# A change to a kernel

A Trainium2 kernel in raw Bass. Each change is traced through the code before it is run; then its result is given, and at the end why.

## The inputs

From the reference program:

~~~python
kernel_name = 'mk_xattn_ffn_d1_seqx_r2_861f9f'
~~~

The reference program's inputs, by name, type and shape:

~~~text
x: float32 [2, 2048, 512]
ctx_1024: float32 [2, 77, 512]
L0_xattn_Wq: float32 [512, 512]
L0_xattn_bq: float32 [512]
L0_xattn_Wk: float32 [512, 512]
L0_xattn_bk: float32 [512]
L0_xattn_Wv: float32 [512, 512]
L0_xattn_bv: float32 [512]
L0_xattn_Wo: float32 [512, 512]
L0_xattn_bo: float32 [512]
L0_ffn_w_gate: float32 [1408, 512]
L0_ffn_w_up: float32 [1408, 512]
L0_ffn_w_down: float32 [512, 1408]
~~~

## The kernel

This version passes the check below. Parts that the changes do not touch are left out, as marked.

~~~python
from contextlib import ExitStack
import concourse.bass as bass
from concourse import mybir
F32 = mybir.dt.float32
F32R = mybir.dt.float32r
BF16 = mybir.dt.bfloat16
I16 = mybir.dt.int16
ACT = mybir.ActivationFunctionType
ALU = mybir.AluOpType
AX = mybir.AxisListType
P = 128
B, SEQ, E = 2, 2048, 512
CTX = 77
HEADS, HD = 16, 32
FF = 1408
EC = E // P
FC = FF // P
T = B * SEQ // P
# ... lines 19 to 26 left out
HALF_ROWS = HALF_HEADS * CTX
PV_CHUNKS = -(-HALF_ROWS // P)
VW = HD + 1
def pv_chunk(k):
    lo, hi = k * P, min((k + 1) * P, HALF_ROWS)
    return hi - lo, lo // CTX, (hi - 1) // CTX
PLACED = sum(pv_chunk(k)[2] - pv_chunk(k)[1] + 1 for k in range(PV_CHUNKS))
PV_HEADS = max(pv_chunk(k)[2] - pv_chunk(k)[1] + 1 for k in range(PV_CHUNKS))
BLK = 16
QMAX = 6.0
TINY = 1e-12
TIES_DOWN = 1.0 - 2.0 ** -23
EXP_MASK = 0x7F80
HALF_BIT = 0x0040
ULP_SHIFT = 2.0 ** 22
ULP_FLOOR = 1.5 * ULP_SHIFT
RING = 5
# ... lines 44 to 49 stand in the diff
    return not isinstance(value, int) or value > 0
def bcast(ap, n):
    return ap.unsqueeze(2).to_broadcast([ap.shape[0], ap.shape[1], n])
def blocks(ap):
    return ap.rearrange("p (b k) -> p b k", k=BLK)
class Part:
    def __init__(self, lo=None, hi=None):
        self.cols = slice(lo, hi)
        self.blocks = slice(lo and lo // BLK, hi and hi // BLK)
ALL = Part()
class Quant:
    def __init__(self, ctx, nc, name, n):
        nb = n // BLK
        sb = lambda s, shape, dt=F32: ctx.enter_context(nc.sbuf_tensor(f"{name}_{s}", shape, dt))
        sem = lambda s: ctx.enter_context(nc.semaphore(f"{name}_{s}"))
        self.amax, self.scale = sb("amax", [P, nb]), sb("scale", [P, nb])
        self.inv, self.ninv = sb("inv", [P, nb]), sb("ninv", [P, nb])
        self.z, self.magic = sb("z", [P, n]), sb("magic", [P, n], BF16)
        self.amax_ready, self.scale_ready = sem("amax_ready"), sem("scale_ready")
        self.inv_ready, self.ninv_ready = sem("inv_ready"), sem("ninv_ready")
        self.z_ready, self.shifted_ready = sem("z_ready"), sem("shifted_ready")
        self.magic_ready, self.sum_ready, self.grid_ready = sem("magic_ready"), sem("sum_ready"), sem("grid_ready")
    def block_max(self, v, src, part=ALL):
        v.tensor_reduce(self.amax[:, part.blocks], blocks(src[:, part.cols]), AX.X, ALU.max,
                        apply_absolute_value=True).then_inc(self.amax_ready, 1)
    def block_scale(self, v, done, factor=1.0 / QMAX, part=ALL):
        v.wait_ge(self.amax_ready, done)
        v.tensor_scalar(self.scale[:, part.blocks], self.amax[:, part.blocks], factor, TINY,
                        ALU.mult, ALU.max).then_inc(self.scale_ready, 1)
    def invert(self, v, done, part=ALL):
        v.wait_ge(self.scale_ready, done)
        v.reciprocal(self.inv[:, part.blocks], self.scale[:, part.blocks]).then_inc(self.inv_ready, 1)
    def negate(self, v, done, factor=1.0, part=ALL):
        v.wait_ge(self.inv_ready, done)
        v.tensor_scalar(self.ninv[:, part.blocks], self.inv[:, part.blocks], factor, -TIES_DOWN,
                        ALU.mult, ALU.mult).then_inc(self.ninv_ready, 1)
    def divide(self, v, done, src, part=ALL):
        v.wait_ge(self.ninv_ready, done)
        v.tensor_tensor(blocks(self.z[:, part.cols]), blocks(src[:, part.cols]), bcast(self.ninv[:, part.blocks], BLK),
                        ALU.mult).then_inc(self.z_ready, 1)
    def shift(self, s, done, part=ALL):
        s.wait_ge(self.z_ready, done)
        s.activation(self.magic[:, part.cols], self.z[:, part.cols], ACT.Copy, scale=ULP_SHIFT).then_inc(self.shifted_ready, 1)
    def make_magic(self, v, done, part=ALL):
        v.wait_ge(self.shifted_ready, done)
        magic = self.magic[:, part.cols].bitcast(I16)
        v.tensor_scalar(magic, magic, EXP_MASK, HALF_BIT, ALU.bitwise_and, ALU.bitwise_or).then_inc(self.magic_ready, 1)
    def add_magic(self, v, done, part=ALL):
        v.wait_ge(self.magic_ready, done)
        v.scalar_tensor_tensor(out=self.z[:, part.cols], in0=self.magic[:, part.cols], scalar=ULP_FLOOR,
                               in1=self.z[:, part.cols], op0=ALU.max, op1=ALU.add).then_inc(self.sum_ready, 1)
    def take_magic(self, v, done, part=ALL):
        v.wait_ge(self.sum_ready, done)
        v.scalar_tensor_tensor(out=self.z[:, part.cols], in0=self.magic[:, part.cols], scalar=ULP_FLOOR,
                               in1=self.z[:, part.cols], op0=ALU.max, op1=ALU.subtract).then_inc(self.grid_ready, 1)
    def rescale(self, v, done, out, part=ALL):
        v.wait_ge(self.grid_ready, done)
        return v.tensor_tensor(blocks(out[:, part.cols]), blocks(self.z[:, part.cols]),
                               bcast(self.scale[:, part.blocks], BLK), ALU.mult)
# ... lines 109 to 116 left out
class Shared:
    def __init__(self, ctx, nc):
        sb = lambda name, shape, dt=F32: ctx.enter_context(nc.sbuf_tensor(name, shape, dt))
        self.ident = sb("ident", [P, P])
        self.half_neg, self.eps = sb("half_neg", [P, 1]), sb("eps", [P, 1])
        self.minus_one, self.over_qmax = sb("minus_one", [P, 1]), sb("over_qmax", [P, 1])
        self.wguh, self.wgul = sb("wguh", [P, EC, 2 * FF], F32R), sb("wgul", [P, EC, 2 * FF], F32R)
        self.xin = sb("xin", [P, RING, E])
# ... lines 125 to 129 left out
        self.x1_stored, self.wd_stored = ctx.enter_context(nc.semaphore("x1_stored")), ctx.enter_context(nc.semaphore("wd_stored"))
GU_PIECES = 2 * FC
PIECES = GU_PIECES + FC
class FfnInput:
    def __init__(self, ctx, nc, k):
        sb = lambda name, shape: ctx.enter_context(nc.sbuf_tensor(name, shape, F32))
        sem = lambda name: ctx.enter_context(nc.semaphore(name))
# ... lines 137 to 140 left out
        self.x1_loaded = sem("f_x1_loaded")
        self.stats_ready, self.mv_ready, self.nmean_ready = sem("f_stats_ready"), sem("f_mv_ready"), sem("nmean_ready")
        self.veps_ready, self.rstd_ready, self.rstd_q_ready = sem("f_veps_ready"), sem("f_rstd_ready"), sem("rstd_q_ready")
        self.xc_ready, self.xq_ready = sem("xc_ready"), sem("xq_ready")
        self.xqT_done, self.xqh_ready, self.xql_ready = sem("xqT_done"), sem("xqh_ready"), sem("xql_ready")
    def x1(self, t):
        return self.k.xin[:, (t + T) % RING, :]
    def load(self, sp, t, src):
        if reached(t):
            sp.wait_ge(self.x1_loaded, 16 * t)
        sp.dma_start(self.x1(t), src).then_inc(self.x1_loaded, 16)
# ... lines 152 to 157 left out
    def scalars(self, pool, t):
        pool.wait_ge(self.mv_ready, t + 1)
        pool.tensor_tensor(self.nmean[:], self.mv[:, 0:1], self.k.minus_one[:], ALU.mult).then_inc(self.nmean_ready, 1)
        pool.tensor_tensor(self.veps[:], self.mv[:, 1:2], self.k.eps[:], ALU.add).then_inc(self.veps_ready, 1)
        pool.wait_ge(self.veps_ready, t + 1)
        if reached(t):
            pool.wait_ge(self.quant.ninv_ready, PIECES + t)
        pool.tensor_tensor(self.rstd[:], self.veps[:], self.k.half_neg[:], ALU.pow).then_inc(self.rstd_ready, 1)
        pool.wait_ge(self.rstd_ready, t + 1)
        pool.tensor_tensor(self.rstd_q[:], self.rstd[:], self.k.over_qmax[:], ALU.mult).then_inc(self.rstd_q_ready, 1)
    def centre(self, act, t):
# ... lines 169 to 172 left out
        act.activation(self.k.xn[:], self.x1(t), ACT.Identity, bias=self.nmean[:, 0:1], scale=1.0).then_inc(self.xc_ready, 1)
    def block_max(self, dve, t):
        dve.wait_ge(self.xc_ready, t + 1)
        self.quant.block_max(dve, self.k.xn[:])
    def invert(self, dve, t):
        dve.wait_ge(self.rstd_q_ready, t + 1)
        self.quant.block_scale(dve, PIECES + t + 1, factor=self.rstd_q[:, 0:1])
        self.quant.invert(dve, PIECES + t + 1)
    def divide(self, dve, t):
        self.quant.negate(dve, PIECES + t + 1, factor=self.rstd[:, 0:1])
        self.quant.divide(dve, PIECES + t + 1, self.k.xn[:])
    def rescale(self, dve, t):
        if reached(t):
            dve.wait_ge(self.xqT_done, t)
        self.quant.rescale(dve, PIECES + t + 1, self.k.w_q[:]).then_inc(self.xq_ready, 1)
    def transpose(self, pe, t):
        pe.wait_ge(self.xq_ready, t + 1)
        if reached(t):
            pe.wait_ge(self.xql_ready, t)
        for c in range(EC):
            last = pe.transpose(self.k.xn_ps[:, c * P:(c + 1) * P], self.k.w_q[:, c * P:(c + 1) * P], self.k.ident[:])
        last.then_inc(self.xqT_done, 1)
    def high(self, act, t):
        act.wait_ge(self.xqT_done, t + 1)
        act.activation(self.k.xnh[:].rearrange("p c k -> p (c k)"), self.k.xn_ps[:], ACT.Copy).then_inc(self.xqh_ready, 1)
    def low(self, dve, t):
        dve.wait_ge(self.xqh_ready, t + 1)
        dve.tensor_tensor(self.k.xnl[:].rearrange("p c k -> p (c k)"), self.k.xn_ps[:],
                          self.k.xnh[:].rearrange("p c k -> p (c k)").bitcast(F32), ALU.subtract).then_inc(self.xql_ready, 1)
def attention(nc, k, f, x, ctx_in, Wq, bq, Wk, bk, Wv, bv, Wo, bo, w_gate, w_up, w_down, x1_dram, wd_dram):
    with ExitStack() as ctx:
        sb = lambda name, shape, dt=F32: ctx.enter_context(nc.sbuf_tensor(name, shape, dt))
        ps = lambda name, shape: ctx.enter_context(nc.psum_tensor(name, shape, F32))
        sem = lambda name: ctx.enter_context(nc.semaphore(name))
        TP = 3
        ident = k.ident
# ... lines 209 to 219 left out
        x_loaded, piece_loaded, v_placed = sem("x_loaded"), sem("piece_loaded"), sem("v_placed")
# ... lines 221 to 252 left out
        w_loaded, in_loaded = [sem(f"w_loaded{i}") for i in range(4)], sem("in_loaded")
        ident_zero, ident_ready, const_ready = sem("ident_zero"), sem("ident_ready"), sem("const_ready")
        wt_done, wth_ready, wtl_ready = sem("wt_done"), sem("wth_ready"), sem("wtl_ready")
        small_done, small_ready = sem("small_done"), sem("small_ready")
        k_done, kbd_ready = sem("k_done"), sem("kbd_ready")
        v_done, v_ready = sem("v_done"), sem("v_ready")
        rows_loaded = sem("rows_loaded")
        zeroed, pool_consts = sem("zeroed"), sem("pool_consts")
        stats_ready, mv_ready, veps_ready, rstd_ready, xn_ready = (sem(n) for n in (
            "stats_ready", "mv_ready", "veps_ready", "rstd_ready", "xn_ready"))
        xb_ready = sem("xb_ready")
        xnT_done, xnh_ready, xnl_ready = sem("xnT_done"), sem("xnh_ready"), sem("xnl_ready")
        q_done, q_copied, qT_done, q_ready = sem("q_done"), sem("q_copied"), sem("qT_done"), sem("q_ready")
        s_done, smax_ready, nsmax_ready, probs_ready = (sem(n) for n in ("s_done", "smax_ready", "nsmax_ready", "probs_ready"))
        pT_done, pT_ready = sem("pT_done"), sem("pT_ready")
        pv_done, rsum_ready, att_ready = sem("pv_done"), sem("rsum_ready"), sem("att_ready")
        atT_done, ath_ready, atl_ready = sem("atT_done"), sem("ath_ready"), sem("atl_ready")
        wo_done, x1_ready, x1_stored = sem("wo_done"), sem("x1_ready"), k.x1_stored
        wq_ready, wT_done = sem("wq_ready"), sem("wT_done")
        wh_ready, wl_ready, wd_stored = sem("wh_ready"), sem("wl_ready"), k.wd_stored
        x_t = x.rearrange("b (t p) d -> (b t) p d", p=P)
        x1_t = x1_dram.rearrange("(t p) d -> t p d", p=P)
        LAST = T + 1
        LOOPS = [(4, TB), (TB + 1, GU_PIECES - 2), (GU_PIECES, T - 2)]
        def run(eng, iteration):
            a = 0
            for lo, hi in LOOPS + [(LAST + 1, LAST + 1)]:
                for one in range(a, lo):
                    iteration(one, one + 2)
                if lo < hi:
                    with eng.Fori(lo, hi) as i:
                        iteration(i, i + 2, down=(lo >= GU_PIECES))
                a = hi
# ... lines 286 to 291 left out
        def _(sp):
            def load(t):
                if reached(t):
                    sp.wait_ge(x_loaded, 16 * t)
                sp.dma_start(xin[:, t % RING, :], x_t[t]).then_inc(x_loaded, 16)
            def store(t):
                sp.wait_ge(x1_ready, t + 1)
                if reached(t):
                    sp.wait_ge(x1_stored, 16 * t)
                sp.dma_start(x1_t[t], x1[:, t % 2, :]).then_inc(x1_stored, 16)
            def load_piece(n):
                if n >= 2:
                    sp.wait_ge(wquant.z_ready, n - 1)
                if n >= 1:
                    sp.wait_ge(piece_loaded, 16 * n)
# ... lines 307 to 313 left out
                sp.dma_start(dst, src).then_inc(piece_loaded, 16)
            def store_piece(n):
                c = n - GU_PIECES
                sp.wait_ge(wl_ready, n + 1)
                sp.wait_ge(wh_ready, n + 1)
                if c >= 1:
                    sp.wait_ge(wd_stored, 16 * c)
                sp.dma_start(wd_dram[:, :, c, :], wd_out[:, c % 2].bitcast(F32)).then_inc(wd_stored, 16)
# ... lines 322 to 395 left out
        def _(pe):
# ... lines 397 to 512 left out
            def iteration(a, n, down=None):
                if valid(a):
                    project_q(a)
                if valid(a - 2):
                    transpose_att(a - 2)
                if valid(a - 1):
                    transpose_probs(a - 1)
                if valid(a):
                    transpose_q(a)
                if valid(a + 1):
                    transpose_xn(a + 1)
                if valid(a - 2):
                    project_out(a - 2)
                if valid(a):
                    scores(a)
                if valid(a - 1):
                    probs_v(a - 1)
                if piece(n):
                    transpose_piece(n)
                if first_input(a, 0):
                    pe.wait_ge(wl_ready, PIECES)
                    f.transpose(pe, 0)
# ... lines 535 to 548 left out
        def _(act):
            def att_high(t):
# ... lines 551 to 553 left out
                act.activation(ath[:].rearrange("p c k -> p (c k)"), w_ps[:], ACT.Copy).then_inc(ath_ready, 1)
            def q_copy(t):
# ... lines 556 to 558 left out
                act.activation(q[:], q_ps[:], ACT.Copy).then_inc(q_copied, 1)
            def piece_high(n, down):
# ... lines 561 to 570 left out
                act.activation(dst, xn_ps[:].rearrange("p (c k) -> p c k", k=P), ACT.Copy).then_inc(wh_ready, 1)
            def probs_copy(t):
                if reached(t):
                    act.wait_ge(pv_done, 2 * t)
                for bank in range(S_BANKS):
                    n0, n1 = 4 * bank, min(4 * bank + 4, 2 * PV_CHUNKS)
                    act.wait_ge(pT_done, S_BANKS * t + bank + 1)
                    act.activation(probsT[:, n0:n1, :].rearrange("p c k -> p (c k)"), s_ps[:, bank, 0:(n1 - n0) * P],
                                   ACT.Copy).then_inc(pT_ready, 1)
            def xn_high(t):
# ... lines 581 to 583 left out
                act.activation(xnh[:].rearrange("p c k -> p (c k)"), xn_ps[:], ACT.Copy).then_inc(xnh_ready, 1)
# ... lines 585 to 595 left out
            def iteration(a, n, down=None):
                down = n >= GU_PIECES if isinstance(n, int) else down
                if first_input(a, 0):
                    act.wait_ge(xnT_done, T)
                    f.centre(act, 0)
                if first_input(a, 1):
                    f.centre(act, 1)
                if valid(a):
                    q_copy(a)
                if valid(a - 2):
                    att_high(a - 2)
                if valid(a - 1):
                    probs_copy(a - 1)
                if piece(n):
                    wquant.shift(act, n + 1)
                if first_input(a):
                    wquant.shift(act, PIECES + a - T + 2)
                if valid(a + 1):
                    xn_high(a + 1)
                if valid(a):
                    exps(a)
                if piece(n):
                    piece_high(n, down)
                if first_input(a, 0):
                    act.wait_ge(q_done, T)
                    f.high(act, 0)
            def weight_high(i):
                for n in range(i * EC, (i + 1) * EC):
                    act.wait_ge(wt_done, n + 1)
                    act.activation((wkt, wvt, wqh, woh)[i][:, n % EC, :], tp[:, n % TP, :], ACT.Copy).then_inc(wth_ready, 1)
# ... lines 626 to 636 left out
        def _(dve):
            def att_low(t):
# ... lines 639 to 641 left out
                dve.tensor_tensor(atl[:].rearrange("p c k -> p (c k)"), w_ps[:],
                                  ath[:].rearrange("p c k -> p (c k)").bitcast(F32), ALU.subtract).then_inc(atl_ready, 1)
# ... lines 644 to 648 left out
            def xn_low(t):
                dve.wait_ge(xnh_ready, t + 1)
                dve.tensor_tensor(xnl[:].rearrange("p c k -> p (c k)"), xn_ps[:],
                                  xnh[:].rearrange("p c k -> p (c k)").bitcast(F32), ALU.subtract).then_inc(xnl_ready, 1)
            def residual(t):
                dve.wait_ge(wo_done, t + 1)
                dve.wait_ge(xb_ready, t + 1)
                if reached(t - 1):
                    dve.wait_ge(x1_stored, 16 * (t - 1))
                dve.tensor_tensor(x1[:, t % 2, :], w_ps[:], xin[:, t % RING, :], ALU.add).then_inc(x1_ready, 1)
            def score_max(t):
                if reached(t):
                    dve.wait_ge(probs_ready, S_BANKS * t)
                for bank in range(S_BANKS):
# ... lines 663 to 668 left out
                    dve.tensor_scalar(nsmax[:, h0:h1], smax[:, h0:h1], -SCALE, None, ALU.mult).then_inc(nsmax_ready, 1)
            def normalise_att(t):
                if reached(t):
                    dve.wait_ge(atT_done, t)
                for half in range(2):
# ... lines 674 to 678 left out
                    dve.tensor_tensor(att[:, half * 256:(half + 1) * 256].rearrange("p (h d) -> p h d", d=HD),
                                      o[:, :, 0:HD], bcast(rsum[:, heads], HD), ALU.mult).then_inc(att_ready, 1)
            def norm_stats(t):
                dve.wait_ge(x_loaded, 16 * (t + 1))
                dve.bn_stats(stats[:], xin[:, t % RING, :]).then_inc(stats_ready, 1)
# ... lines 684 to 686 left out
            def norm_apply(t):
# ... lines 688 to 690 left out
                dve.tensor_scalar(xn[:], xin[:, t % RING, :], mv[:, 0:1], rstd[:, 0:1],
                                  ALU.subtract, ALU.mult).then_inc(xn_ready, 1)
            def piece_quantised(n):
                if reached(n):
                    dve.wait_ge(wT_done, n)
                wquant.rescale(dve, n + 1, w_q[:]).then_inc(wq_ready, 1)
            def piece_low(n, down):
                dve.wait_ge(wh_ready, n + 1)
                if down:
                    c = n - GU_PIECES
                    high, low = (wd_out[:, c % 2, i, :].rearrange("p (c k) -> p c k", k=P) for i in range(2))
                else:
                    high, low = (w[:, :, bass.ds(n * P, P)] for w in (k.wguh, k.wgul))
                dve.tensor_tensor(low, xn_ps[:].rearrange("p (c k) -> p c k", k=P), high.bitcast(F32),
                                  ALU.subtract).then_inc(wl_ready, 1)
            def iteration(a, n, down=None):
                down = n >= GU_PIECES if isinstance(n, int) else down
# ... lines 708 to 712 left out
                if first_input(a):
                    f.block_max(dve, u)
                if valid(a - 2):
                    att_low(a - 2)
                if first_input(a):
                    f.invert(dve, u)
                    f.divide(dve, u)
                if piece(n):
                    wquant.block_scale(dve, n + 1)
                    wquant.invert(dve, n + 1)
                    wquant.negate(dve, n + 1)
                    wquant.divide(dve, n + 1, w)
                if valid(a):
                    q_bias(a)
                if piece(n):
                    wquant.make_magic(dve, n + 1)
                    wquant.add_magic(dve, n + 1)
                if first_input(a):
                    wquant.make_magic(dve, PIECES + u + 1)
                    wquant.add_magic(dve, PIECES + u + 1)
                if valid(a + 1):
                    xn_low(a + 1)
                if piece(n):
                    wquant.take_magic(dve, n + 1)
                if first_input(a):
                    wquant.take_magic(dve, PIECES + u + 1)
# ... lines 739 to 742 left out
                if first_input(a):
                    if u == 0:
                        dve.wait_ge(wT_done, PIECES)
                    f.rescale(dve, u)
# ... lines 747 to 750 left out
                elif a - T + 2 in (0, 1):
                    f.norm_stats(dve, a - T + 2)
# ... lines 753 to 756 left out
                if piece(n):
                    piece_low(n, down)
                if first_input(a, 0):
                    f.low(dve, 0)
            def biases():
                dve.wait_ge(ident_ready, 1)
                dve.tensor_copy(ident16[:], ident[:])
# ... lines 764 to 783 left out
                dve.wait_ge(v_done, b + 1)
                dve.tensor_tensor(vext[:, b, :, :, 0:HD].rearrange("s a h d -> s (a h) d"),
                                  vp[0:CTX, b, :].rearrange("s (h d) -> s h d", d=HD),
                                  bv_all[:].rearrange("s (h d) -> s h d", d=HD), ALU.add).then_inc(v_ready, 1)
            def weight_low(i):
                hi, lo = ((wqh, wql), (woh, wol))[i - 2]
                for n in range(i * EC, (i + 1) * EC):
                    dve.wait_ge(wth_ready, n + 1)
                    dve.tensor_tensor(lo[:, n % EC, :], tp[:, n % TP, :], hi[:, n % EC, :].bitcast(F32),
                                      ALU.subtract).then_inc(wtl_ready, 1)
            biases()
            iteration(-2, 0)
            iteration(-1, 1)
            values(0)
            values(1)
            weight_low(2)
# ... lines 800 to 806 stand in the diff
        ident = k.ident
# ... lines 808 to 817 stand in the diff
        hq_ps = ps("hq_ps", [P, 2, 4, P])
        d_ps = ps("d_ps", [P, E])
# ... lines 820 to 840 stand in the diff
                iteration(a)
            with eng.Fori(LOOP_FROM, LOOP_TO) as a:
                iteration(a)
            for a in range(LOOP_TO, LAST + 1):
                iteration(a)
        block = ctx.enter_context(nc.Block())
        @block.sync
        def _(sp):
            def store(t):
                sp.wait_ge(y_ready, t + 1)
# ... lines 851 to 869 stand in the diff
                if c == 0:
                    pe.wait_ge(f.xqh_ready, t + 1)
                    pe.wait_ge(f.xql_ready, t + 1)
                cols = slice(c * GU_N, (c + 1) * GU_N)
                if reached(GU * t + c - 1):
                    pe.wait_ge(silu_ready, GU * t + c - 1)
                split_matmuls(pe, g_ps[:, c % 2, 0:GU_N], [
                    (xqh[:, d, :], xql[:, d, :], k.wguh[:, d, cols], k.wgul[:, d, cols]) for d in range(EC)
                ]).then_inc(gate_done, 1)
            def up(t, c):
                cols = slice(FF + c * GU_N, FF + (c + 1) * GU_N)
                if reached(GU * t + c - 1):
                    pe.wait_ge(hid_ready, GU * t + c - 1)
# ... lines 883 to 931 stand in the diff
            def silu_of_gate(t, c):
                act.wait_ge(gate_done, GU * t + c + 1)
# ... lines 934 to 971 stand in the diff
            def gate_times_up(t, c):
                dve.wait_ge(silu_ready, GU * t + c + 1)
# ... lines 974 to 1071 stand in the diff
    import numpy as _np
    import concourse.bacc as _bacc
    from concourse.bass_utils import run_bass_kernel_spmd as _run
    nc = _bacc.Bacc("TRN2", target_bir_lowering=False, num_devices=1)
    arrays, args = {}, []
    for name in _INS:
        a = _np.ascontiguousarray(inputs[name])
        arrays[f"in_{name}_dram"] = a
        args.append(nc.dram_tensor(f"in_{name}_dram", a.shape, mybir.dt.from_np(a.dtype), kind="ExternalInput").ap())
    args.append(nc.dram_tensor("out_0_dram", (B, SEQ, E), F32, kind="ExternalOutput").ap())
    program(nc, *args)
    r = _run(nc, [arrays], core_ids=[0])
    return r.results[0]["out_0_dram"]
~~~

## The check

Each version is built for the chip and then run in the instruction-level simulator with its race detector on. The run must end, and the outputs must be finite and agree with the reference within bounds. A version can fail by a data race, a semaphore race, a deadlock, NaN or inf, wrong values, a read of memory that it has not written, or a refusal by the build. The simulator fills memory that was never written with NaN and refuses most reads of bytes that still belong to an earlier tile. The race detector takes semaphore waits and drains, with what follows from them, as order. Queue order serves between TensorE's matmuls and transposes, except in the row-tile case below; on another engine it does not order a compute instruction's write after an earlier compute instruction's read, whatever the distance. It also counts as data races, when nothing orders them, two engines on one PSUM bank and 32-partition quadrant, reads included; two matmuls from different row tiles of one tiling mode into one bank and quadrant; and two Pool instructions in which different Q7 cores both read or both write the same 16 partitions, the cores being counted from each operand's start partition. A wait on an engine's compute instruction covers its earlier compute instructions. Most reads of SBUF or PSUM bytes last written under another tensor's name are refused, padding included.

## Change 1, to the kernel above

~~~diff
--- before.py
+++ after.py
@@ -44,6 +44,7 @@
 GU_N = 352
 GU = FF // GU_N
 HQ_GROUPS = [(0, 4), (4, 8), (8, FC)]
+FB = FF // BLK
 def valid(t):
     return not isinstance(t, int) or 0 <= t < T
 def reached(value):
@@ -800,7 +801,7 @@
             weight_low(3)
             keys()
             run(dve, iteration)
-def feed_forward(nc, k, f, x1_dram, wd_dram, out):
+def feed_forward(nc, k, f, x1_dram, wd_dram, st_dram, out):
     with ExitStack() as ctx:
         sb = lambda name, shape, dt=F32: ctx.enter_context(nc.sbuf_tensor(name, shape, dt))
         sem = lambda name: ctx.enter_context(nc.semaphore(name))
@@ -808,10 +809,15 @@
         wd = sb("wd", [P, 2, FC, E], F32R)
         silu = sb("silu", [P, 2, GU_N])
         hid = sb("hid", [P, FF])
-        hidq = sb("hidq", [P, FF])
+        hqf = sb("hqf", [P, FC, P])
         hqh, hql = sb("hqh", [P, FC, P], F32R), sb("hql", [P, FC, P], F32R)
         y = sb("y", [P, 2, E])
         hquant = Quant(ctx, nc, "hquant", FF)
+        hg = sb("hg", [P, FF], BF16)
+        hgt = sb("hgt", [P, FC, P], BF16)
+        scale_cols = sb("scale_cols", [P, FB])
+        scale_rows = sb("scale_rows", [FB, P])
+        scale_wide = sb("scale_wide", [P, FC, P])
         ps = lambda name, shape: ctx.enter_context(nc.psum_tensor(name, shape, F32))
         g_ps = ps("g_ps", [P, 2, 512])
         u_ps = ps("u_ps", [P, 2, 512])
@@ -820,21 +826,23 @@
         wd_loaded = sem("wd_loaded")
         xqh, xql, xquant = k.xnh, k.xnl, k.quant
         gate_done, up_done, silu_ready, hid_ready = (sem(n) for n in ("gate_done", "up_done", "silu_ready", "hid_ready"))
-        hq_ready, hqT_done, hqh_ready, hql_ready = (sem(n) for n in ("hq_ready", "hqT_done", "hqh_ready", "hql_ready"))
+        cols_ready, rows_done, rows_ready = sem("cols_ready"), sem("rows_done"), sem("rows_ready")
+        rows_stored, wide_loaded, hgt_loaded = sem("rows_stored"), sem("wide_loaded"), sem("hgt_loaded")
+        hqf_ready, hqh_ready, hql_ready = sem("hqf_ready"), sem("hqh_ready"), sem("hql_ready")
+        last_ready, lastT_done, lasth_ready, lastl_ready = (sem(n) for n in (
+            "last_ready", "lastT_done", "lasth_ready", "lastl_ready"))
         down_done, y_ready, y_stored = sem("down_done"), sem("y_ready"), sem("y_stored")
         x1_t = x1_dram.rearrange("(t p) d -> t p d", p=P)
         out_t = out.rearrange("b (t p) d -> (b t) p d", p=P)
         NG = len(HQ_GROUPS)
+        END = T - 1
+        lasth, lastl = (w[:, 0, 0:FF].rearrange("p (c k) -> p c k", k=P) for w in (k.wguh, k.wgul))
         FIRST_PART, LAST_PART = Part(None, 2 * GU_N), Part(2 * GU_N, None)
-        def split(t):
-            return isinstance(t, int) and t in (0, T - 1)
-        def quantised(t, part=None):
-            if isinstance(t, int) and t == 0:
-                return 1 if part is FIRST_PART else 2
-            if isinstance(t, int) and t == T - 1:
-                return T + 1 if part is FIRST_PART else T + 2
-            return t + 2
-        LAST = T + 1
+        def looped(t):
+            return not isinstance(t, int) or 0 <= t < END
+        def is_end(t):
+            return isinstance(t, int) and t == END
+        LAST = T + 2
         LOOP_FROM, LOOP_TO = 4, T - 1
         def run(eng, iteration):
             for a in range(LOOP_FROM):
@@ -851,19 +859,39 @@
                 if reached(t):
                     sp.wait_ge(y_stored, 16 * t)
                 sp.dma_start(out_t[t], y[:, t % 2, :]).then_inc(y_stored, 16)
+            def scales_out(t):
+                sp.wait_ge(rows_ready, t + 1)
+                sp.dma_start(st_dram.rearrange("b (c k) -> (b c) k", k=P), scale_rows[:]).then_inc(rows_stored, 16)
+            def grid_transposed(t):
+                sp.wait_ge(hquant.grid_ready, t + 1)
+                if reached(t):
+                    sp.wait_ge(hqf_ready, t)
+                sp.dma_start_transpose(hgt[:], hg[:]).then_inc(hgt_loaded, 16)
+            def scales_in(t):
+                sp.wait_ge(rows_stored, 16 * (t + 1))
+                for b in range(P // BLK):
+                    sp.dma_start(scale_wide[b * BLK:(b + 1) * BLK, :, :].rearrange("p c k -> p (c k)"),
+                                 st_dram[b:b + 1, :].to_broadcast([BLK, FF])).then_inc(wide_loaded, 16)
             sp.wait_ge(k.wd_stored, 16 * FC)
             sp.dma_start(wd[:].bitcast(F32), wd_dram).then_inc(wd_loaded, 16)
             sp.wait_ge(k.x1_stored, 16 * T)
-            for t in range(T - RING):
-                store(t)
-                f.load(sp, t + RING, x1_t[t + RING])
-            for t in range(T - RING, T):
-                store(t)
+            for a in range(T + 3):
+                if looped(a - 1):
+                    scales_out(a - 1)
+                if valid(a - 3):
+                    store(a - 3)
+                    if a - 3 + RING < T:
+                        f.load(sp, a - 3 + RING, x1_t[a - 3 + RING])
+                if looped(a - 1):
+                    grid_transposed(a - 1)
+                    scales_in(a - 1)
             sp.wait_ge(y_stored, 16 * T)
         @block.gpsimd
         def _(pool):
-            with pool.Fori(2, T) as t:
-                f.scalars(pool, t)
+            def iteration(a):
+                if not isinstance(a, int) or 2 <= a + 1 < T:
+                    f.scalars(pool, a + 1)
+            run(pool, iteration)
         @block.tensor
         def _(pe):
             def gate(t, c):
@@ -883,49 +911,62 @@
                 split_matmuls(pe, u_ps[:, c % 2, 0:GU_N], [
                     (xqh[:, d, :], xql[:, d, :], k.wguh[:, d, cols], k.wgul[:, d, cols]) for d in range(EC)
                 ]).then_inc(up_done, 1)
-            def transpose_hq(t, g):
-                pe.wait_ge(hq_ready, quantised(t, FIRST_PART if g == 0 else LAST_PART))
-                if reached(NG * t + g - 1):
-                    pe.wait_ge(hql_ready, NG * t + g - 1)
+            def scales_transposed(t):
+                pe.wait_ge(cols_ready, t + 1)
+                if reached(t):
+                    pe.wait_ge(rows_ready, t)
+                pe.transpose(hq_ps[0:FB, 0, 0, :], scale_cols[:], ident[:]).then_inc(rows_done, 1)
+            def last_transposed(g):
+                pe.wait_ge(last_ready, 1 if g == 0 else 2)
+                if g < 2:
+                    pe.wait_ge(rows_ready, END)
+                else:
+                    pe.wait_ge(lastl_ready, g - 1)
                 c0, c1 = HQ_GROUPS[g]
                 for c in range(c0, c1):
-                    transposed = pe.transpose(hq_ps[:, g % 2, c - c0, :], hidq[:, c * P:(c + 1) * P], ident[:])
-                transposed.then_inc(hqT_done, 1)
+                    transposed = pe.transpose(hq_ps[:, g % 2, c - c0, :], hquant.z[:, c * P:(c + 1) * P], ident[:])
+                transposed.then_inc(lastT_done, 1)
             def down(t):
                 if reached(t):
                     pe.wait_ge(y_ready, t)
                 else:
                     pe.wait_ge(wd_loaded, 16)
+                high, low = (lasth, lastl) if is_end(t) else (hqh, hql)
                 for g, (c0, c1) in enumerate(HQ_GROUPS):
-                    pe.wait_ge(hqh_ready, NG * t + g + 1)
-                    pe.wait_ge(hql_ready, NG * t + g + 1)
+                    if is_end(t):
+                        pe.wait_ge(lasth_ready, g + 1)
+                        pe.wait_ge(lastl_ready, g + 1)
+                    elif g == 0:
+                        pe.wait_ge(hqh_ready, t + 1)
+                        pe.wait_ge(hql_ready, t + 1)
                     for c in range(c0, c1):
-                        pe.matmul(d_ps[:], hqh[:, c, :], wd[:, 0, c, :], start=(c == 0), stop=False)
-                        pe.matmul(d_ps[:], hqh[:, c, :], wd[:, 1, c, :], start=False, stop=False)
-                        summed = pe.matmul(d_ps[:], hql[:, c, :], wd[:, 0, c, :], start=False, stop=(c == FC - 1))
+                        pe.matmul(d_ps[:], high[:, c, :], wd[:, 0, c, :], start=(c == 0), stop=False)
+                        pe.matmul(d_ps[:], high[:, c, :], wd[:, 1, c, :], start=False, stop=False)
+                        summed = pe.matmul(d_ps[:], low[:, c, :], wd[:, 0, c, :], start=False, stop=(c == FC - 1))
                 summed.then_inc(down_done, 1)
             def iteration(a):
                 if valid(a):
                     gate(a, 0)
                     up(a, 0)
+                if looped(a - 1):
+                    scales_transposed(a - 1)
+                if valid(a):
                     gate(a, 1)
                     up(a, 1)
                     gate(a, 2)
-                if valid(a):
                     up(a, 2)
-                if valid(a - 1):
-                    transpose_hq(a - 1, 0)
-                if valid(a):
                     gate(a, 3)
-                if valid(a - 1):
-                    transpose_hq(a - 1, 1)
-                if valid(a):
-                    up(a, 3)
                 if valid(a + 1):
                     f.transpose(pe, a + 1)
-                if valid(a - 1):
-                    transpose_hq(a - 1, 2)
-                    down(a - 1)
+                if valid(a):
+                    up(a, 3)
+                if is_end(a - 1):
+                    last_transposed(0)
+                    last_transposed(1)
+                if valid(a - 2):
+                    down(a - 2)
+                if is_end(a - 1):
+                    last_transposed(2)
             run(pe, iteration)
         @block.scalar
         def _(act):
@@ -934,38 +975,55 @@
                 if reached(GU * t + c - 1):
                     act.wait_ge(hid_ready, GU * t + c - 1)
                 act.activation(silu[:, c % 2, :], g_ps[:, c % 2, 0:GU_N], ACT.Silu).then_inc(silu_ready, 1)
-            def hq_high(t, g):
-                act.wait_ge(hqT_done, NG * t + g + 1)
-                if g == 0:
-                    if reached(t):
-                        act.wait_ge(down_done, t)
-                    else:
-                        act.wait_ge(k.x1_stored, 16 * T)
+            def turn_scales(t):
+                act.wait_ge(hquant.scale_ready, t + 1)
+                if reached(t):
+                    act.wait_ge(rows_done, t)
+                act.activation(scale_cols[:].rearrange("p (b c) -> p b c", c=FC),
+                               hquant.scale[:].rearrange("p (c b) -> p b c", c=FC), ACT.Copy).then_inc(cols_ready, 1)
+            def scale_rows_out(t):
+                act.wait_ge(rows_done, t + 1)
+                if reached(t):
+                    act.wait_ge(rows_stored, 16 * t)
+                act.activation(scale_rows[:], hq_ps[0:FB, 0, 0, :], ACT.Copy).then_inc(rows_ready, 1)
+            def hq_high(t):
+                act.wait_ge(hqf_ready, t + 1)
+                if reached(t):
+                    act.wait_ge(down_done, t)
+                act.activation(hqh[:], hqf[:], ACT.Copy).then_inc(hqh_ready, 1)
+            def last_high(g):
+                act.wait_ge(lastT_done, g + 1)
                 c0, c1 = HQ_GROUPS[g]
-                act.activation(hqh[:, c0:c1, :], hq_ps[:, g % 2, 0:c1 - c0, :], ACT.Copy).then_inc(hqh_ready, 1)
+                act.activation(lasth[:, c0:c1, :], hq_ps[:, g % 2, 0:c1 - c0, :], ACT.Copy).then_inc(lasth_ready, 1)
             def iteration(a):
                 if valid(a + 1) and reached(a):
                     f.centre(act, a + 1)
-                if valid(a - 1):
-                    hquant.shift(act, quantised(a - 1), LAST_PART if split(a - 1) else ALL)
+                if looped(a - 1):
+                    turn_scales(a - 1)
+                    hquant.shift(act, a)
+                if is_end(a - 1):
+                    hquant.shift(act, T + 1, LAST_PART)
                 if valid(a + 1) and reached(a):
                     xquant.shift(act, PIECES + a + 2)
                 if valid(a):
-                    for c in range(3):
-                        silu_of_gate(a, c)
-                if valid(a - 1):
-                    hq_high(a - 1, 0)
-                if split(a):
-                    hquant.shift(act, quantised(a, FIRST_PART), FIRST_PART)
+                    silu_of_gate(a, 0)
+                if looped(a - 1):
+                    scale_rows_out(a - 1)
+                if valid(a):
+                    silu_of_gate(a, 1)
+                    silu_of_gate(a, 2)
+                if looped(a - 1):
+                    hq_high(a - 1)
+                if is_end(a):
+                    hquant.shift(act, T, FIRST_PART)
                 if valid(a):
                     silu_of_gate(a, 3)
-                if valid(a - 1):
-                    hq_high(a - 1, 1)
                 if valid(a + 1):
                     act.wait_ge(up_done, GU * (a + 1))
                     f.high(act, a + 1)
-                if valid(a - 1):
-                    hq_high(a - 1, 2)
+                if is_end(a - 1):
+                    for g in range(NG):
+                        last_high(g)
             run(act, iteration)
         @block.vector
         def _(dve):
@@ -974,98 +1032,107 @@
                 dve.wait_ge(up_done, GU * t + c + 1)
                 dve.tensor_tensor(hid[:, c * GU_N:(c + 1) * GU_N], u_ps[:, c % 2, 0:GU_N], silu[:, c % 2, :],
                                   ALU.mult).then_inc(hid_ready, 1)
-            def hq_low(t, g):
-                dve.wait_ge(hqh_ready, NG * t + g + 1)
+            def grid(t):
+                dve.wait_ge(hquant.sum_ready, t + 1)
+                if reached(t):
+                    dve.wait_ge(hgt_loaded, 16 * t)
+                dve.scalar_tensor_tensor(out=hg[:], in0=hquant.magic[:], scalar=ULP_FLOOR, in1=hquant.z[:],
+                                         op0=ALU.max, op1=ALU.subtract).then_inc(hquant.grid_ready, 1)
+            def hq_full(t):
+                dve.wait_ge(hgt_loaded, 16 * (t + 1))
+                dve.wait_ge(wide_loaded, 16 * (P // BLK) * (t + 1))
+                dve.tensor_tensor(hqf[:], hgt[:], scale_wide[:], ALU.mult).then_inc(hqf_ready, 1)
+            def hq_low(t):
+                dve.wait_ge(hqh_ready, t + 1)
+                dve.tensor_tensor(hql[:], hqf[:], hqh[:].bitcast(F32), ALU.subtract).then_inc(hql_ready, 1)
+            def last_low(g):
+                dve.wait_ge(lasth_ready, g + 1)
                 c0, c1 = HQ_GROUPS[g]
-                dve.tensor_tensor(hql[:, c0:c1, :], hq_ps[:, g % 2, 0:c1 - c0, :], hqh[:, c0:c1, :].bitcast(F32),
-                                  ALU.subtract).then_inc(hql_ready, 1)
+                dve.tensor_tensor(lastl[:, c0:c1, :], hq_ps[:, g % 2, 0:c1 - c0, :], lasth[:, c0:c1, :].bitcast(F32),
+                                  ALU.subtract).then_inc(lastl_ready, 1)
+            def quantise_last(part, done):
+                hquant.block_max(dve, hid[:], part)
+                hquant.block_scale(dve, done, part=part)
+                hquant.invert(dve, done, part=part)
+                hquant.negate(dve, done, part=part)
+                hquant.divide(dve, done, hid[:], part)
+            def round_last(part, done):
+                hquant.make_magic(dve, done, part)
+                hquant.add_magic(dve, done, part)
+                hquant.take_magic(dve, done, part)
+                hquant.rescale(dve, done, hquant.z[:], part).then_inc(last_ready, 1)
             def add_residual(t):
                 dve.wait_ge(down_done, t + 1)
                 if reached(t - 1):
                     dve.wait_ge(y_stored, 16 * (t - 1))
                 dve.tensor_tensor(y[:, t % 2, :], d_ps[:], f.x1(t), ALU.add).then_inc(y_ready, 1)
             def iteration(a):
-                h, x = valid(a - 1), valid(a + 1) and reached(a)
-                part, done = LAST_PART if split(a - 1) else ALL, quantised(a - 1)
+                h, x = looped(a - 1), valid(a + 1) and reached(a)
+                done = a
                 if h:
-                    hquant.block_max(dve, hid[:], part)
+                    hquant.block_max(dve, hid[:])
                 if x:
                     f.norm_stats(dve, a + 1)
                 if h:
-                    hquant.block_scale(dve, done, part=part)
-                    hquant.invert(dve, done, part=part)
-                    hquant.negate(dve, done, part=part)
-                    hquant.divide(dve, done, hid[:], part)
+                    if reached(a - 1):
+                        dve.wait_ge(cols_ready, a - 1)
+                    hquant.block_scale(dve, done)
+                    hquant.invert(dve, done)
+                    hquant.negate(dve, done)
+                    hquant.divide(dve, done, hid[:])
+                if is_end(a - 1):
+                    quantise_last(LAST_PART, T + 1)
+                if valid(a - 3):
+                    add_residual(a - 3)
                 if x:
                     f.block_max(dve, a + 1)
                     f.invert(dve, a + 1)
                     f.divide(dve, a + 1)
                 if h:
-                    hquant.make_magic(dve, done, part=part)
-                    hquant.add_magic(dve, done, part=part)
-                if valid(a - 2) and not (h and split(a - 1)):
-                    add_residual(a - 2)
+                    hquant.make_magic(dve, done)
+                    hquant.add_magic(dve, done)
                 if x:
                     xquant.make_magic(dve, PIECES + a + 2)
                 if h:
-                    hquant.take_magic(dve, done, part=part)
+                    grid(a - 1)
                 if x:
                     xquant.add_magic(dve, PIECES + a + 2)
                 if valid(a):
                     gate_times_up(a, 0)
-                if h:
-                    if reached(a - 1):
-                        dve.wait_ge(hqT_done, NG * (a - 1))
-                    hquant.rescale(dve, done, hidq[:], part).then_inc(hq_ready, 1)
-                if valid(a - 2) and h and split(a - 1):
-                    add_residual(a - 2)
                 if x:
                     xquant.take_magic(dve, PIECES + a + 2)
                     f.rescale(dve, a + 1)
                 if valid(a):
                     gate_times_up(a, 1)
-                if split(a):
-                    first = quantised(a, FIRST_PART)
+                    gate_times_up(a, 2)
+                if h:
+                    hq_full(a - 1)
+                    hq_low(a - 1)
+                if is_end(a):
                     dve.wait_ge(hid_ready, GU * a + 2)
-                    hquant.block_max(dve, hid[:], FIRST_PART)
-                    hquant.block_scale(dve, first, part=FIRST_PART)
-                    hquant.invert(dve, first, part=FIRST_PART)
-                    hquant.negate(dve, first, part=FIRST_PART)
-                    hquant.divide(dve, first, hid[:], FIRST_PART)
-                if valid(a):
-                    gate_times_up(a, 2)
-                if valid(a - 1):
-                    hq_low(a - 1, 0)
-                if split(a):
-                    hquant.make_magic(dve, first, FIRST_PART)
-                    hquant.add_magic(dve, first, FIRST_PART)
-                    hquant.take_magic(dve, first, FIRST_PART)
-                    if reached(a):
-                        dve.wait_ge(hqT_done, NG * a - 1)
-                    hquant.rescale(dve, first, hidq[:], FIRST_PART).then_inc(hq_ready, 1)
-                    if valid(a - 1):
-                        hq_low(a - 1, 1)
+                    dve.wait_ge(cols_ready, END)
+                    quantise_last(FIRST_PART, T)
+                    round_last(FIRST_PART, T)
+                if valid(a):
                     gate_times_up(a, 3)
-                else:
-                    if valid(a):
-                        gate_times_up(a, 3)
-                    if valid(a - 1):
-                        hq_low(a - 1, 1)
                 if valid(a + 1):
                     f.low(dve, a + 1)
-                if valid(a - 1):
-                    hq_low(a - 1, 2)
+                if is_end(a - 1):
+                    round_last(LAST_PART, T + 1)
+                    for g in range(NG):
+                        last_low(g)
                 if valid(a):
                     dve.wait_ge(hid_ready, GU * (a + 1))
             run(dve, iteration)
 def program(nc, x, ctx_in, Wq, bq, Wk, bk, Wv, bv, Wo, bo, w_gate, w_up, w_down, out):
     x1_dram = nc.dram_tensor("x1_dram", (B * SEQ, E), F32, kind="Internal").ap()
     wd_dram = nc.dram_tensor("wd_dram", (P, 2, FC, E), F32, kind="Internal").ap()
+    st_dram = nc.dram_tensor("st_dram", (P // BLK, FC * P), F32, kind="Internal").ap()
     with ExitStack() as ctx:
         k = Shared(ctx, nc)
         f = FfnInput(ctx, nc, k)
         attention(nc, k, f, x, ctx_in, Wq, bq, Wk, bk, Wv, bv, Wo, bo, w_gate, w_up, w_down, x1_dram, wd_dram)
-        feed_forward(nc, k, f, x1_dram, wd_dram, out)
+        feed_forward(nc, k, f, x1_dram, wd_dram, st_dram, out)
 _INS = ['x', 'ctx_1024', 'L0_xattn_Wq', 'L0_xattn_bq', 'L0_xattn_Wk', 'L0_xattn_bk', 'L0_xattn_Wv', 'L0_xattn_bv',
         'L0_xattn_Wo', 'L0_xattn_bo', 'L0_ffn_w_gate', 'L0_ffn_w_up', 'L0_ffn_w_down']
 def kernel(**inputs):
~~~

### Trace

1. The diff in order.
- `FB = FF // BLK` = 88. `feed_forward` gains `st_dram`, DRAM [8, 1408].
- Buffers: `hidq` becomes `hqf` (same 5632 bytes); new `hg`, `hgt`, `scale_cols`, `scale_rows`, `scale_wide`.
- Semaphores: the `hq_ready`/`hqT_done` set gives way to cols, rows, wide, hgt, hqf and last ones. `END` = 31, `LAST` = 34; `lasth`/`lastl` alias `k.wguh`/`k.wgul`.
- SP: `scales_out`, `grid_transposed`, `scales_in`; the store trails by 3. Pool: `Fori` becomes `run`.
- PE: the scale transpose uses `hq_ps` bank 0; `down` trails by 2; `last_transposed` is new.
- ACT: `turn_scales`, `scale_rows_out`, `hq_high`, `last_high`; the `k.x1_stored` wait goes.
- DVE: `grid`, `hq_full`, `hq_low`, and a separate path for tile 31.

2. Space, per partition. `wguh`+`wgul` 90112, `wd` 45056, `xin` 10240, `ident` 512, the four input tiles `xn`, `w_q`, `xnh`, `xnl` 8192 (declarations left out, sizes by use), a 512-wide Quant 3584: 157696. FFN: `silu` 2816, `hid` 5632, `hqf` 5632, `hqh`/`hql` 11264, `y` 4096, `hquant` 1408+5632+2816 = 9856: 39296, giving 196992. New: 2816+2816+352+512+5632 = 12128, giving 209120. The Trainium skill's SBUF page puts about 208 KiB as usable. About 3,700 bytes remain for [P, 1] scalars and statistics. It fits as far as the printed lines show. PSUM is unchanged.

3. Are the scales permuted correctly? Block index of `scale` is c*8+b. `turn_scales` writes column b*11+c. The transpose gives row b*11+c, column token; `hq_ps[0:88, 0, 0, :]` is [88, 128], in one bank. `st_dram` seen as `(b c) k` has row stride 128, since 11*128 = 1408, so `st_dram[b, c*128+k]` is token k's scale for block c*8+b. `scale_wide[16b+j, c, k]` gets it by broadcast. Feature c*128+16b+j lies in that block, and the DMA transpose puts `hg[k, c*128+p]` at `hgt[p, c, k]`. The values agree.

4. Is bf16 for `hg` lossy? The grid is 0 to 6 in half or coarser steps, exact in bf16. `max(magic) - (magic + z)` restores the sign that `-TIES_DOWN` flipped. `hqf` is fp32. The transpose is 2-byte, issued from SP, 128 rows, to SBUF, which the DMA page requires; all transposes come from one queue, so the two-stream corruption does not arise.

5. SP buffer reuse, tile t. `hg`: `grid(t)` waits `hgt_loaded` 16t. `hgt`: `grid_transposed(t)` waits `hqf_ready` t. `scale_wide`: `scales_in(t)` follows that same wait. Eight DMAs give 128 per tile, and `wide_loaded` 128(t+1) cannot be met by the next batch, because that batch needs `hqf_ready` t+1, which follows this wait. `scale_rows` waits `rows_stored` 16t.

6. `st_dram` write after read: does `scales_out(t+1)` overtake the loads of t? It waits `rows_ready` t+2, raised by ACT in iteration t+2. ACT in iteration t+1 passed `hq_high(t)`, `wait_ge(hqf_ready, t + 1)`, and DVE raised that after `wide_loaded`. Ordered.

7. DVE against itself. `z` and `magic`: after `grid(t)` DVE waits `hgt_loaded` 16(t+1), and SP issued that DMA only after `grid_ready` t+1, so `divide(t+1)` and ACT's next shift are ordered. `scale`: `cols_ready` t is waited before `block_scale`. `hid`: `make_magic` waits for the shift, which follows the divide, before `gate_times_up(a, 0)`.

8. `hqf`: `hq_low(t)` reads it on DVE and `hq_full(t+1)` overwrites it. `down(t)` is not waited in between. But `gate_times_up(a, 3)` follows `hq_low` in the queue and the iteration ends with `dve.wait_ge(hid_ready, GU * (a + 1))`; a wait on an engine's compute instruction covers its earlier compute instructions. Closed. `hqh` waits `down_done` t; `hql` follows `hqh_ready`.

9. Progress in a middle trip, a=10. DVE quantises tile 9, adds residual 7 (needs `down_done` 8, PE iteration 9), then handles x tile 11. SP: `scales_out(9)` needs ACT's `scale_rows_out(9)`, which follows `silu_of_gate(10, 0)`; `store(7)` needs `y_ready` 8; load 12; then the transpose. PE runs gate/up 0, scale transpose 9, gates and ups 1 and 2, gate 3, `f.transpose(11)` (DVE rescales 11 between chunks 0 and 1), up 3, `down(8)`, whose `hqh_ready` 9 and `y_ready` 8 exist. ACT's `hq_high(9)` waits `hqf_ready` 10 and `down_done` 9; that down depends on neither `hq_high(9)` nor silu 3. DVE reaches `hq_full(9)` after chunk 2. No cycle.

10. Is x loaded in time? `norm_stats(a+1)` needs load a+1, issued in SP step a-1 after residual a-4, done in DVE iteration a-1. Besides that residual and SP's own earlier DMAs, step a-1 needs only `rows_ready` a-1 before that load. Closed. The first five tiles' loads are in left-out lines. Pool covers tiles 2,3,4 unrolled, 5..31 in the loop: the old range.

11. First trips: a=0 runs no quantisation; a=1 quantises tile 0, `reached(0)` being false. `down(0)` at a=2 waits `wd_loaded` 16. `add_residual(0)` at a=3. SP runs a=0..34, so store(31) is at 34, and DVE's residual 31 also.

12. End path. Counts through tile 30 are 31; FIRST_PART is 32 = T, LAST_PART 33. At a=31 DVE waits `hid_ready` 126, covering columns 0..703, and `cols_ready` 31; ACT shifts after `hq_high(30)`, which DVE has passed. `last_ready` 1 covers group 0 (columns 0..511); group 1 waits 2. At a=32 PE does groups 0 and 1 in banks 0 and 1 after `rows_ready` 31, then `down(30)`, then group 2 in bank 0 after `lastl_ready` 1. ACT reads precede DVE reads of a bank by `lasth_ready`. `down(31)` at a=33 waits `y_ready` 31, raised by DVE in iteration 33.

13. `lasth`/`lastl` overwrite weights. ACT waits `lastT_done`, which covers every earlier PE matmul, tile 31's included; DVE follows via `lasth_ready`. Both are written before `down(31)` reads them. Closed.

14. The removed `act.wait_ge(k.x1_stored, 16 * T)` guarded `hqh` against attention's memory. SP waits the same value before issuing `scales_out(0)` and the first transpose; `hqf_ready` 1 follows `hgt_loaded` 16, so `hqh`, `hql`, `hqf`, `hgt` and `scale_wide` are covered. `hg`, `scale_cols` and `scale_rows` are written earlier or without that chain. Do they lie over `x1` or `wd_out`, still being read by a store? They sit behind `hquant`, about 84 KB above the start of the freed region, whereas the guarded buffers sit at 59 to 70 KB. Attention's allocations are left out, so this stays open; the old guard points to `x1` lying lower.

15. Weighing. Arithmetic, counts, order and the tail close. The riskiest new access is DVE's overwrite of `hqf`, closed by `dve.wait_ge(hid_ready, GU * (a + 1))`. What remains is a possible overlap with a late store, and the narrow space. The forecast is a pass.

Verdict before the run: it passes the check (chance of passing: 77 in 100).

### Result

The version passed the check. It also gave the right result on a Trainium2 chip.

## Why change 1 passed

A near version deadlocked:

~~~text
DeadlockException: Deadlock detected!
simulate(): machine quiescent with 5 timeline(s) still parked — deadlock:
  The program has branches, so an instruction said to be still to come may never run.
  Core 0: SP is stuck at I-4009 (EventSemaphore, just before kernel.py:861): y_ready (Sem205) is 31 and must be >= 32. Everything found on this core that adds to it has run; DVE I-5637 (TensorTensor, kernel.py:1068) is the last in program order.
  Core 0: PL is stuck at I-5652 (EventSemaphore): barrier_Pool_Activation_PE_DVE_SP_gather (Sem96) is 3 and must be >= 4. SP I-5649 (Drain, just after kernel.py:861) would add 1, but comes 3 instructions after I-4009, where SP is stuck.
[cut]
~~~

From that version to this one:

~~~diff
--- before.py
+++ after.py
@@ -843,5 +843,5 @@
         def is_end(t):
             return isinstance(t, int) and t == END
-        LAST = T + 1
+        LAST = T + 2
         LOOP_FROM, LOOP_TO = 4, T - 1
         def run(eng, iteration):
~~~

The drain at the end could most easily have broken. In this change DVE adds the residual three iterations late: `if valid(a - 3): add_residual(a - 3)`. Tile 31 is therefore finished only at a = 34. The engines stop at `range(LOOP_TO, LAST + 1)`, and `LAST = T + 2` makes 34 the last trip. SP has its own bound, `range(T + 3)`, which also ends at 34, where `store(31)` runs `sp.wait_ge(y_ready, t + 1)`, that is 32.

The near version kept `LAST = T + 1`. Its compute engines ended at a = 33, where `add_residual(30)` brings `y_ready` to 31. `down(31)` had its turn at a = 33, but no instruction added tile 31's residual. SP still went to 34. The message says just this: `y_ready` is 31 and must be >= 32, everything that adds to it has run, and DVE I-5637 is the last. Pool's barrier stands at 3 of 4 only because SP's Drain I-5649 comes after I-4009.

The deciding rule is from the code: each engine's trip range must contain the last tile plus that engine's own largest lag, and every wait needs its increment. The unmatched wait is a fault of the program itself, so a chip would hang on it too (not run there).

The trace in hindsight. The forecast was right. Step 11 decided it: SP "runs a=0..34, so store(31) is at 34, and DVE's residual 31 also". Step 12 adds that `down(31)` at a=33 has its `y_ready` 31. Step 2 rested on input tile sizes taken from use and on scalars not printed; the build that passed settles the roughly 3,700 bytes left. Step 14 left open whether `hg`, `scale_cols` or `scale_rows` lie over memory that a late attention store still reads, because those allocations are left out; the race detector found nothing there. Step 10 left the first five loads to lines not printed, and the run completed.

To carry over. When a change makes one stage trail by another iteration, compute for each engine the last trip as last tile plus lag, and check it against that engine's own loop bound, above all where one engine has a separate bound from the shared one.
